# A change to a kernel

A Trainium2 kernel in Tile for eight cores. Each change is traced through the code before it is run; then its result is given, and at the end why.

## The inputs

From the reference program:

~~~python
kernel_name = 'mk_adj_preln_d2_adj_128_656e69'
~~~

The reference program's inputs, by name, type and shape, before any split over the cores:

~~~text
x: bfloat16 [16, 1024, 128]
adj: bfloat16 [16, 1024, 1024]
nodemask: bfloat16 [16, 1024]
L0_gnn_weight: bfloat16 [4, 128, 128]
L0_gnn_w_ih: bfloat16 [4, 384, 128]
L0_gnn_w_hh: bfloat16 [4, 384, 128]
L0_gnn_b_ih: bfloat16 [4, 384]
L0_gnn_b_hh: bfloat16 [4, 384]
L1_gnn_W: bfloat16 [4, 128, 128]
L1_gnn_b: bfloat16 [4, 128]
L1_gnn_gamma: bfloat16 [4, 128]
L1_gnn_beta: bfloat16 [4, 128]
~~~

## The kernel

This version passes the check below.

~~~python
from concourse import mybir
from concourse.libnrt import (
    PhysicalAddress,
    get_dma_mask_from_physical,
    logical_to_physical_core_id,
)
BF = mybir.dt.bfloat16
F32 = mybir.dt.float32
ACT = mybir.ActivationFunctionType
ALU = mybir.AluOpType
EPS = 1e-5
NTOT = 16384.0
def input_shard_spec():
    c = ("core_a", "core_b", "hbm")
    return {"x": (c, None, None), "adj": (c, None, None), "nodemask": (c, None)}
def kernel(tc, ins, outs):
    nc = tc.nc
    out = outs[0]
    x, adj, nodemask = ins["x"], ins["adj"], ins["nodemask"]
    v, s_, pe, gp, sp = nc.vector, nc.scalar, nc.tensor, nc.gpsimd, nc.sync
    with (
        tc.sbuf_pool(name="const", bufs=1) as cp,
        tc.sbuf_pool(name="work", bufs=2) as wp,
        tc.sbuf_pool(name="state", bufs=4) as hp,
        tc.tile_pool(name="dram", bufs=1, space=mybir_dram()) as dp,
        tc.psum_pool(name="psA", bufs=2) as psA,
        tc.psum_pool(name="psG", bufs=1) as psG,
        tc.psum_pool(name="psT", bufs=2) as psT,
    ):
        E = mybir.EngineType
        xs = [cp.tile([128, 8, 128], BF, name=f"x{b}") for b in range(2)]
        xr = [cp.tile([128, 8, 128], BF, name=f"xr{b}") for b in range(2)]
        A = [cp.tile([128, 8, 1024], BF, name=f"A{b}") for b in range(2)]
        AT = [cp.tile([128, 8, 1024], BF, name=f"AT{b}") for b in range(2)]
        wn = [cp.tile([128, 3, 128], BF, name=f"wn{j}") for j in range(2)]
        w0n = cp.tile([128, 128], BF, name="w0n")
        rows = cp.tile([36, 128], BF, name="rows")
        wT = {nm: cp.tile([128, 4, 384], BF, name=f"{nm}T") for nm in ("w_ih", "w_hh")}
        W0T = cp.tile([128, 4, 128], BF, name="W0T")
        W1 = cp.tile([128, 4, 128], BF, name="W1")
        bbc = cp.tile([128, 384], BF, name="bbc")
        maskb = cp.tile([128, 2, 1024], BF, name="maskb")
        def load_x(b):
            for h in range(2):
                sp.dma_start(
                    out=xs[b][:, h * 4 : h * 4 + 4, :],
                    in_=x[b, h * 512 : (h + 1) * 512, :].rearrange("(k p) c -> p k c", p=128),
                )
        def load_A(b, hf, k):
            sp.dma_start(
                out=A[b][:, k : k + 4, hf * 512 : (hf + 1) * 512],
                in_=adj[b, k * 128 : (k + 4) * 128, hf * 512 : (hf + 1) * 512].rearrange("(k p) n -> p k n", p=128),
            )
        def load_AT(i):
            sp.dma_start(out=AT[i // 8][:, i % 8, :],
                         in_=adj[i // 8, :, (i % 8) * 128 : (i % 8 + 1) * 128], transpose=True)
        with tc.manual_schedule(engines={E.SP}):
            load_x(0)
            load_A(0, 0, 0)
            sp.dma_start(out=wn[0][:], in_=ins["L0_gnn_w_ih"][0].rearrange("(g p) d -> p g d", p=128))
            sp.dma_start(out=w0n[:], in_=ins["L0_gnn_weight"][0])
            sp.dma_start(out=wn[1][:], in_=ins["L0_gnn_w_hh"][0].rearrange("(g p) d -> p g d", p=128))
            load_A(0, 0, 4)
            load_x(1)
            load_A(0, 1, 0)
            load_A(0, 1, 4)
            for hf in range(2):
                for k in (0, 4):
                    load_A(1, hf, k)
        ident = cp.tile([128, 128], BF, name="ident")
        identf = cp.tile([128, 128], F32, name="identf")
        ones = cp.tile([128, 128], F32, name="ones")
        gp.memset(ones[:], 1.0)
        gp.affine_select(out=identf[:], in_=ones[:], compare_op=ALU.is_equal, fill=0.0, base=0,
                         pattern=[[-1, 128]], channel_multiplier=1)
        gp.dma_start(out=rows[0:12, :], in_=ins["L0_gnn_b_ih"][:, :].rearrange("l (g p) -> (l g) p", p=128))
        gp.dma_start(out=rows[12:24, :], in_=ins["L0_gnn_b_hh"][:, :].rearrange("l (g p) -> (l g) p", p=128))
        gp.dma_start(out=rows[24:28, :], in_=ins["L1_gnn_gamma"][:, :])
        gp.dma_start(out=rows[28:32, :], in_=ins["L1_gnn_beta"][:, :])
        gp.dma_start(out=rows[32:36, :], in_=ins["L1_gnn_b"][:, :])
        mhalf = cp.tile([128, 4], F32, name="mhalf")
        gp.memset(mhalf[:], -0.5)
        epsT = cp.tile([128, 1], F32, name="epsT")
        v.memset(epsT[:], EPS)
        dummy = cp.tile([128, 1], F32, name="dummy")
        dummy2 = cp.tile([128, 1], F32, name="dummy2")
        al = [cp.tile([128, 8, 12 if i == 3 else 8], F32, name=f"al{i}") for i in range(4)]
        gp.memset(al[3][:], 0.0)
        hNt = [[cp.tile([128, 8, 132], BF, name=f"hN{b}{j}") for j in range(2)] for b in range(2)]
        for b in range(2):
            for j in range(2):
                gp.memset(hNt[b][j][:, :, 128:129], 1.0)
        def gq(q):
            return A[q // 2][:].rearrange("p k n -> p (k n)")[:, (q % 2) * 3584 : (q % 2 + 1) * 3584].rearrange(
                "p (r e) -> p r e", r=7
            )
        class LN:
            def __init__(self, src, dst4, use_sqrt, ndve, late=False):
                self.late = late
                self.src, self.dst, self.use_sqrt, self.nact = src, dst4, use_sqrt, 4 - ndve
                self.mv = wp.tile([128, 4, 2], F32, name="lnmv")
                self.rs = wp.tile([128, 4], F32, name="lnrs")
                self.nm = wp.tile([128, 4], F32, name="lnnm")
            def stats(self):
                st = wp.tile([128, 4, 6], F32, name="lnst")
                for k in range(4):
                    v.bn_stats(out=st[:, k, :], in_=self.src(k))
                for k in range(4):
                    v.bn_aggr(out=self.mv[:, k, :], in_=st[:, k, :])
                if not self.late:
                    self.stats2()
            def stats2(self):
                if self.use_sqrt:
                    self.sd = wp.tile([128, 4], F32, name="lnsd")
                    s_.activation(self.sd[:], self.mv[:, :, 1], ACT.Sqrt, bias=epsT[:])
                else:
                    v.tensor_scalar(self.rs[:], self.mv[:, :, 1], EPS, None, ALU.add)
                    gp.tensor_tensor(self.rs[:], self.rs[:], mhalf[:], ALU.pow)
            def scale(self):
                if self.use_sqrt:
                    v.reciprocal(self.rs[:], self.sd[:])
                v.scalar_tensor_tensor(out=self.nm[:], in0=self.mv[:, :, 0], scalar=-1.0, in1=self.rs[:],
                                       op0=ALU.mult, op1=ALU.mult)
            def apply(self):
                rs, nm, na = self.rs, self.nm, self.nact
                for k in range(na):
                    s_.activation(self.dst[:, k, :], self.src(k), ACT.Relu, bias=nm[:, k : k + 1], scale=rs[:, k : k + 1])
                for k in range(na, 4):
                    v.tensor_scalar(self.dst[:, k, :], self.src(k), rs[:, k : k + 1], nm[:, k : k + 1], ALU.mult, ALU.add)
                if na < 4:
                    v.tensor_scalar(self.dst[:, na:, :], self.dst[:, na:, :], 0.0, None, ALU.max)
        def a_mm(p, lhs, rhs, hf, ks):
            for k in ks:
                pe.matmul(p[:], lhs[:, k, 0:128], rhs[:, k, hf * 512 : (hf + 1) * 512], start=(k == 0), stop=(k == 7))
        hT = [None, None]
        hNd = [None, None]
        cols = cp.tile([128, 36], F32, name="cols")
        brz = cp.tile([128, 12], F32, name="brz")
        nb = cp.tile([128, 384], BF, name="nb")
        weff = cp.tile([128, 4, 384], BF, name="weff")
        hz = [cp.tile([128, 1024], BF, name=f"hz{b}") for b in range(2)]
        nz = [cp.tile([128, 1024], BF, name=f"nz{b}") for b in range(2)]
        hmT = [cp.tile([128, 1024], BF, name=f"hmT{b}") for b in range(2)]
        hN = [hNt[0][0], hNt[1][0]]
        degc = cp.tile([128, 16], F32, name="degc")
        degb = cp.tile([128, 2048], F32, name="degb")
        def make_weff(l):
            p = psT.tile([128, 512], F32, name="pt")
            pe.matmul(p[:, 0:384], W0T[:, l, :], wT["w_ih"][:, l, :], start=True, stop=True)
            s_.copy(weff[:, l, :], p[:, 0:384])
        def input_ln(b, ndve):
            hNd[b] = hp.tile([128, 8, 128], BF, name=f"hNd{b}", bufs=2)
            return [LN(lambda k, h=h: xs[b][:, h * 4 + k, :], hNd[b][:, h * 4 : h * 4 + 4, :], b == 0, ndve[h])
                    for h in range(2)]
        def input_T(b, h, evac):
            if b == 0:
                p = psT.tile([128, 512], F32, name="pt")
            else:
                p = psG.tile([128, 512], F32, name=("px", "ph")[h])
            for kk in range(4):
                pe.matmul(p[:, kk * 128 : (kk + 1) * 128], hNd[b][:, h * 4 + kk, :], ident[:], start=True, stop=True)
            evac(hT[b][:, h * 512 : (h + 1) * 512], p[:])
        def weights0(j):
            nm = ("w_ih", "w_hh")[j]
            p = psG.tile([128, 512], F32, name=("pr", "pz")[j])
            for g in range(3):
                pe.matmul(p[:, g * 128 : (g + 1) * 128], wn[j][:, g, :], ident[:], start=True, stop=True)
            if j == 0:
                pe.matmul(p[:, 384:512], w0n[:], ident[:], start=True, stop=True)
                s_.copy(W0T[:, 0, :], p[:, 384:512])
            (s_.copy if j == 0 else v.tensor_copy)(wT[nm][:, 0, :], p[:, 0:384])
        def biases():
            if True:
                pc = psT.tile([128, 512], F32, name="pt")
                pe.matmul(pc[:, 0:36], rows[:], ident[0:36, 0:36], start=True, stop=True)
                s_.copy(cols[:], pc[:, 0:36])
                v.tensor_add(brz[:], cols[:, 0:12], cols[:, 12:24])
        class Gate:
            def __init__(self, b, l, hf, mT, hnew, hNnew):
                self.b, self.l, self.hf, self.mT, self.hnew, self.hNnew = b, l, hf, mT, hnew, hNnew
                self.sl = slice(hf * 512, (hf + 1) * 512)
                self.h = hT[b]
            def mm(self):
                wi, wh = weff[:, self.l, :], wT["w_hh"][:, self.l, :]
                h, sl, mT = self.h, self.sl, self.mT
                self.pr = psG.tile([128, 512], F32, name="pr")
                self.pz = psG.tile([128, 512], F32, name="pz")
                if self.hf == 1 and self.b == 1 and self.l == 3:
                    self.px = psA.tile([128, 512], F32, name="pa")
                    self.ph = psA.tile([128, 512], F32, name="pa")
                elif self.hf == 0:
                    self.px = psG.tile([128, 512], F32, name="px")
                    self.ph = psG.tile([128, 512], F32, name="ph")
                else:
                    self.px = psT.tile([128, 512], F32, name="pt")
                    self.ph = psT.tile([128, 512], F32, name="pt")
                pe.matmul(self.pr[:], wh[:, 0:128], h[:, sl], start=True, stop=False)
                pe.matmul(self.pr[:], wi[:, 0:128], mT[:], start=False, stop=True)
                pe.matmul(self.ph[:], wh[:, 256:384], h[:, sl], start=True, stop=True)
                pe.matmul(self.px[:], wi[:, 256:384], mT[:], start=True, stop=True)
                pe.matmul(self.pz[:], wh[:, 128:256], h[:, sl], start=True, stop=False)
                pe.matmul(self.pz[:], wi[:, 128:256], mT[:], start=False, stop=True)
            def r(self):
                l = self.l
                self.rt = wp.tile([128, 512], BF, name="r")
                s_.activation(self.rt[:], self.pr[:], ACT.Sigmoid, bias=brz[:, l * 3 : l * 3 + 1])
            def t(self):
                l = self.l
                self.tt = wp.tile([128, 512], F32, name="t")
                v.scalar_tensor_tensor(out=self.tt[:], in0=self.ph[:], scalar=cols[:, 12 + l * 3 + 2 : 12 + l * 3 + 3],
                                       in1=self.rt[:], op0=ALU.add, op1=ALU.mult)
                v.tensor_add(self.tt[:], self.tt[:], self.px[:])
            def z(self):
                l = self.l
                self.zt = wp.tile([128, 512], BF, name="z")
                s_.activation(self.zt[:], self.pz[:], ACT.Sigmoid, bias=brz[:, l * 3 + 1 : l * 3 + 2])
            def n(self):
                l = self.l
                self.nt = wp.tile([128, 512], BF, name="n")
                s_.activation(self.nt[:], self.tt[:], ACT.Tanh, bias=cols[:, l * 3 + 2 : l * 3 + 3])
            def blend(self):
                b, sl, n, hf = self.b, self.sl, self.nt, self.hf
                d = wp.tile([128, 512], BF, name="d")
                v.tensor_sub(d[:], self.h[:, sl], n[:])
                v.tensor_mul(d[:], self.zt[:], d[:])
                v.tensor_add(self.hnew[:, sl], n[:], d[:])
                sp.dma_start(out=self.hNnew[:, hf * 4 : hf * 4 + 4, :], in_=self.hnew[:, sl], transpose=True)
            def pre(self, e=v):
                b, sl = self.b, self.sl
                zm = wp.tile([128, 512], BF, name="zm")
                self.c = wp.tile([128, 512], BF, name="cm")
                e.tensor_tensor(zm[:], self.zt[:], maskb[:, b, sl], ALU.mult)
                e.tensor_tensor(hz[b][:, sl], self.h[:, sl], zm[:], ALU.mult)
                e.tensor_tensor(self.c[:], maskb[:, b, sl], zm[:], ALU.subtract)
            def post(self):
                v.tensor_mul(nz[self.b][:, self.sl], self.nt[:], self.c[:])
        def bnd_T(b, hf):
            p = psT.tile([128, 512], F32, name="pt")
            pe.matmul(p[:], ident[:], xs[b][:, hf * 4 : hf * 4 + 4, :].rearrange("p k c -> p (k c)"), start=True, stop=False)
            for src in (hz, nz):
                for kk in range(4):
                    k = hf * 4 + kk
                    pe.matmul(p[:, kk * 128 : (kk + 1) * 128], src[b][:, k * 128 : (k + 1) * 128], ident[:],
                              start=False, stop=(src is nz and kk == 3))
            return LN(lambda k: p[:, k * 128 : (k + 1) * 128], hN[b][:, hf * 4 : hf * 4 + 4, 0:128], b == 1,
                      4 if b == 0 and hf == 1 else 0, b == 1)
        def rowsum(i, on_act):
            b, k = i // 8, i % 8
            if on_act:
                junk = wp.tile([128, 1024], BF, name="junka")
                s_.activation(junk[:], A[b][:, k, :], ACT.Copy, scale=-1.0, accum_out=degc[:, i : i + 1])
            else:
                junk = wp.tile([128, 1024], BF, name="junk")
                v.tensor_scalar(junk[:], A[b][:, k, :], -1.0, 0.0, ALU.mult, ALU.add, accum_out=degc[:, i : i + 1])
        def deg_finish():
            pd = psT.tile([128, 512], F32, name="pt")
            pe.matmul(pd[0:16, 0:128], degc[:], identf[:], start=True, stop=True)
            degr = cp.tile([16, 128], F32, name="degr")
            v.tensor_copy(degr[:], pd[0:16, 0:128])
            degd = dp.tile([16, 128], F32, name="degd")
            sp.dma_start(out=degd[:], in_=degr[:])
            sp.dma_start(out=degb[:], in_=degd[:].flatten().partition_broadcast(128))
        def evac_m(hf, p):
            m = wp.tile([128, 512], BF, name=f"mT{hf}")
            s_.copy(m[:], p[:])
            return m
        def step(b, l, nsum, nAT, hooks={}, pas=None):
            hook = lambda nm: hooks[nm]() if nm in hooks else None
            if pas is not None:
                m0 = evac_m(0, pas[0])
                a_mm(pas[1], hNd[b], A[b], 1, range(8))
            else:
                pas = [psA.tile([128, 512], F32, name="pa") for _ in range(2)]
                a_mm(pas[0], hNd[b], A[b], 0, range(8))
                m0 = evac_m(0, pas[0])
                if nsum > 0:
                    rowsum(cnt[0], True)
                    cnt[0] += 1
                a_mm(pas[1], hNd[b], A[b], 1, range(4))
                if b == 0:
                    make_weff(l)
                hook("m")
                hook("a")
                a_mm(pas[1], hNd[b], A[b], 1, range(4, 7))
                hook("a2")
                a_mm(pas[1], hNd[b], A[b], 1, [7])
            hnew = hNnew = None
            if l < 3:
                hnew = hp.tile([128, 1024], BF, name=f"hT{b}", bufs=2)
                hNnew = hp.tile([128, 8, 128], BF, name=f"hNd{b}", bufs=2)
            g0 = Gate(b, l, 0, m0, hnew, hNnew)
            g0.mm()
            m1 = evac_m(1, pas[1])
            hook("g0")
            g1 = Gate(b, l, 1, m1, hnew, hNnew)
            g0.r()
            g0.z()
            hook("t0")
            g0.t()
            if l == 3:
                g1.mm()
                if b == 0:
                    g0.pre()
                g1.r()
                hook("z0")
                if b == 1:
                    g0.pre(gp)
                g1.t()
                g0.n()
                hook("n0")
                g1.z()
                g0.post()
                g1.n()
                g1.pre()
                g1.post()
                for j in range(nsum - 1):
                    rowsum(cnt[0], False)
                    cnt[0] += 1
                return
            g1.mm()
            g1.r()
            hook("t1")
            g1.t()
            g0.n()
            g1.z()
            hook("n0")
            g0.blend()
            g1.n()
            hook("n1")
            g1.blend()
            for j in range(nsum - 1 if l > 0 else nsum):
                rowsum(cnt[0], False)
                cnt[0] += 1
            for _ in range(nAT):
                load_AT(cnt[1])
                cnt[1] += 1
            if l < 3:
                hT[b] = hnew
                hNd[b] = hNnew
        cnt = [0, 0]
        with tc.manual_schedule(engines={E.PE, E.Activation, E.DVE, E.SP, E.Pool}):
            wz = cp.tile([128, 512], BF, name="wz")
            v.memset(wz[:], 0.0)
            pw = psG.tile([128, 512], F32, name="ph")
            for _ in range(12):
                pe.matmul(pw[:], wz[:, 0:128], wz[:], start=True, stop=True)
            v.tensor_copy(ident[:], identf[:])
            pas = [psA.tile([128, 512], F32, name="pa") for _ in range(2)]
            lns = input_ln(0, (2, 4))
            hT[0] = hp.tile([128, 1024], BF, name="hT0", bufs=2)
            lns[0].stats()
            lns[0].scale()
            lns[0].apply()
            a_mm(pas[0], hNd[0], A[0], 0, range(4))
            lns[1].stats()
            input_T(0, 0, s_.copy)
            weights0(0)
            s_.activation(dummy[:], W0T[:, 0, 0:1], ACT.Sigmoid, scale=0.0)
            lns[1].scale()
            lns[1].apply()
            weights0(1)
            make_weff(0)
            a_mm(pas[0], hNd[0], A[0], 0, range(4, 8))
            m0 = evac_m(0, pas[0])
            lns = input_ln(1, (2, 2))
            lns[0].stats()
            input_T(0, 1, v.tensor_copy)
            biases()
            hnew = hp.tile([128, 1024], BF, name="hT0", bufs=2)
            hNnew = hp.tile([128, 8, 128], BF, name="hNd0", bufs=2)
            g0 = Gate(0, 0, 0, m0, hnew, hNnew)
            g0.mm()
            lns[1].stats()
            g0.r()
            g0.z()
            lns[0].scale()
            lns[0].apply()
            g0.t()
            a_mm(pas[1], hNd[0], A[0], 1, range(8))
            m1 = evac_m(1, pas[1])
            pas = [psA.tile([128, 512], F32, name="pa") for _ in range(2)]
            a_mm(pas[0], hNd[1], A[1], 0, range(4))
            g0.n()
            lns[1].scale()
            lns[1].apply()
            g1 = Gate(0, 0, 1, m1, hnew, hNnew)
            g1.mm()
            g1.r()
            g0.blend()
            sp.dma_start(out=W0T[:, 1:4, :].rearrange("d l c -> d (l c)"),
                         in_=ins["L0_gnn_weight"][1:4].rearrange("l c d -> (l c) d"), transpose=True)
            for j, nm in enumerate(("w_ih", "w_hh")):
                sp.dma_start(out=wT[nm][:, 1:4, :].rearrange("d l g -> d (l g)"),
                             in_=ins["L0_gnn_" + nm][1:4].rearrange("l g d -> (l g) d"), transpose=True)
                if j == 0:
                    g1.t()
                    g1.z()
                    g1.n()
                    hT[1] = hp.tile([128, 1024], BF, name="hT1", bufs=2)
                    for h in range(2):
                        input_T(1, h, v.tensor_copy)
                    a_mm(pas[0], hNd[1], A[1], 0, range(4, 8))
                    g1.blend()
            hT[0], hNd[0] = hnew, hNnew
            for b in range(2):
                sp.dma_start(out=xr[b][:].rearrange("p (h k) c -> p h k c", h=2), in_=x[b].rearrange("(h p k) c -> p h k c", h=2, k=4))
            for b in range(2):
                sp.dma_start(out=maskb[:, b, :], in_=nodemask[b, :].partition_broadcast(128))
            sp.dma_start(out=W1[:], in_=ins["L1_gnn_W"][:, :, :].rearrange("l c d -> c l d"))
            sp.dma_start(out=bbc[:], in_=ins["L1_gnn_b"][0:3, :].flatten().partition_broadcast(128))
            step(1, 0, 3, 3, pas=pas)
            v.tensor_scalar(nb[:], bbc[:], -1.0, None, ALU.mult)
            step(0, 1, 3, 3)
            step(1, 1, 3, 3)
            step(0, 2, 3, 3)
            step(1, 2, 3, 4)
            step(0, 3, 1, 0)
            bl = [None, None]
            def b0():
                bl[0] = bnd_T(0, 0)
                bl[0].stats()
            def b01():
                bl[1] = bnd_T(0, 1)
            def b1():
                bl[1].stats()
            def b2():
                bl[0].scale()
                bl[1].scale()
                bl[0].apply()
            def b3():
                bl[1].apply()
            step(1, 3, 0, 0, {"m": deg_finish, "a": b0, "a2": b01, "t0": b1, "z0": b2, "n0": b3})
            gp.tensor_copy(dummy2[:], al[3][:, 0, 0:1])
        with tc.collective(replica_groups=[list(range(8))], shared_outs=[t[:] for t in al] + [A[0][:], A[1][:]], sems=20) as cc:
            def hm_final(b, h):
                sl = slice(h * 512, (h + 1) * 512)
                v.scalar_tensor_tensor(out=hmT[b][:, sl], in0=hz[b][:, sl], scalar=cols[:, 31:32], in1=nz[b][:, sl],
                                       op0=ALU.add, op1=ALU.add)
            def exchange(i, st, mid=None):
                inc = cc.remote_dma_broadcast_einops(al[i][:], st[:], remote_sem=cc.sems[i], repeat="R p f -> S p R f")
                cc.wait_inc(cc.sems[i], inc, acquire=[al[i][:]])
                if mid is not None:
                    mid()
                mm = wp.tile([128, 2], F32, name="mm")
                v.tensor_reduce(mm[:], al[i][:].rearrange("p r (f q) -> p f r q", f=2), mybir.AxisListType.XY, ALU.add)
                var = wp.tile([128, 1], F32, name="var")
                v.scalar_tensor_tensor(out=var[:], in0=mm[:, 0:1], scalar=mm[:, 0:1], in1=mm[:, 1:2],
                                       op0=ALU.mult, op1=ALU.subtract)
                v.tensor_scalar(var[:], var[:], -1.0 / (NTOT * NTOT), 0.0, ALU.mult, ALU.max)
                sd = wp.tile([128, 1], F32, name="sd")
                s_.activation(sd[:], var[:], ACT.Sqrt, bias=epsT[:])
                mean = wp.tile([128, 1], F32, name="mean")
                v.tensor_scalar(mean[:], mm[:, 0:1], 1.0 / NTOT, None, ALU.mult)
                s = wp.tile([128, 1], F32, name="sS")
                v.reciprocal(s[:], sd[:])
                v.tensor_mul(s[:], s[:], cols[:, 24 + i : 25 + i])
                if i == 3:
                    return s, mean
                nt = wp.tile([128, 1], F32, name="nT")
                v.scalar_tensor_tensor(out=nt[:], in0=mean[:], scalar=s[:], in1=cols[:, 28 + i : 29 + i],
                                       op0=ALU.mult, op1=ALU.subtract)
                return s, nt
            def finish_uT(b, hf, p, st):
                u = wp.tile([128, 512], BF, name=f"u{b}{hf}")
                if st is None:
                    (s_.copy if b == 0 or hf == 0 else v.tensor_copy)(u[:], p[:])
                else:
                    s, tps = st
                    tp = tps[b * 2 + hf]
                    v.scalar_tensor_tensor(out=u[:], in0=p[:], scalar=s[:], in1=tp[:], op0=ALU.mult, op1=ALU.add)
                return u
            def gram(b, pg):
                for k in range(8):
                    pe.matmul(pg[:, 0:129], hN[b][:, k, 0:128], hN[b][:, k, 0:129],
                              start=(b == 0 and k == 0), stop=(b == 1 and k == 7))
            def emit_W(b, i, us, mid=None):
                dst = hNt[b][(i + 1) % 2]
                for hf in range(2):
                    if hf == 1 and mid is not None:
                        mid()
                    if b == 0 and i == 0:
                        p = psG.tile([128, 512], F32, name=("pr", "pz")[hf])
                    else:
                        p = psT.tile([128, 512], F32, name="pt")
                    for kk in range(4):
                        pe.matmul(p[:, kk * 128 : (kk + 1) * 128], us[hf][:, kk * 128 : (kk + 1) * 128], W1[:, i, :],
                                  start=True, stop=True)
                    v.tensor_tensor(
                        out=dst[:, hf * 4 : hf * 4 + 4, 0:128],
                        in0=p[:].rearrange("p (k c) -> p k c", k=4),
                        in1=nb[:, i * 128 : (i + 1) * 128].unsqueeze(1).to_broadcast([128, 4, 128]),
                        op=ALU.max,
                    )
                hN[b] = dst
            st3 = cp.tile([128, 12], F32, name="st3")
            h3 = [cp.tile([128, 1024], BF, name=f"h3{b}") for b in range(2)]
            def emit_W3(j, b, c0, n, u):
                hs = h3[b][:, c0 : c0 + n]
                p = psT.tile([128, 512], F32, name="pt") if j % 2 == 0 else psA.tile([128, 512], F32, name="pa")
                pe.matmul(p[:, 0:n], W1[:, 3, :], u, start=True, stop=True)
                s_.activation(hs, p[:, 0:n], ACT.Relu, bias=cols[:, 35:36], accum_out=st3[:, j : j + 1])
                return j, hs, n
            def square3(a, on_act=False):
                j, hs, n = a
                if on_act:
                    sj = wp.tile([128, 512], BF, name="sja")
                    s_.activation(sj[:, 0:n], hs, ACT.Square, scale=NTOT**0.5, accum_out=st3[:, 6 + j : 7 + j])
                    return
                sj = wp.tile([128, 512], BF, name="sj")
                v.scalar_tensor_tensor(out=sj[:, 0:n], in0=hs, scalar=NTOT, in1=hs, op0=ALU.mult, op1=ALU.mult,
                                       accum_out=st3[:, 6 + j : 7 + j])
            with tc.manual_schedule(engines={E.PE, E.DVE, E.Activation}):
                us = {}
                for i in range(4):
                    sT = None
                    if i == 0:
                        p00 = psG.tile([128, 512], F32, name="px")
                        p01 = psG.tile([128, 512], F32, name="ph")
                        p10 = psA.tile([128, 512], F32, name="pa")
                        p11 = psA.tile([128, 512], F32, name="pa")
                    else:
                        p00 = psA.tile([128, 512], F32, name="pa")
                        p01 = psA.tile([128, 512], F32, name="pa")
                        p10 = psG.tile([128, 512], F32, name="pr")
                        p11 = psG.tile([128, 512], F32, name="pz") if i < 3 else None
                    if i == 0:
                        for k in range(5):
                            a_mm(p00, hN[0], AT[0], 0, [k])
                            a_mm(p01, hN[0], AT[0], 1, [k])
                        s_.activation(dummy[:], hN[0][:, 7, 0:1], ACT.Sqrt, scale=0.0, bias=1.0)
                        q0 = bnd_T(1, 0)
                        q0.stats()
                        a_mm(p00, hN[0], AT[0], 0, range(5, 8))
                        a_mm(p01, hN[0], AT[0], 1, range(5, 8))
                        q1 = bnd_T(1, 1)
                        us[0, 0] = finish_uT(0, 0, p00, None)
                        us[0, 1] = finish_uT(0, 1, p01, None)
                        q0.stats2()
                        q0.scale()
                        q0.apply()
                        q1.stats()
                        q1.stats2()
                        q1.scale()
                        q1.apply()
                        emit_W(0, 0, [us[0, 0], us[0, 1]])
                        for k in range(4):
                            a_mm(p10, hN[1], AT[1], 0, [k])
                            a_mm(p11, hN[1], AT[1], 1, [k])
                        a_mm(p10, hN[1], AT[1], 0, range(4, 8))
                        us[1, 0] = finish_uT(1, 0, p10, None)
                        a_mm(p11, hN[1], AT[1], 1, range(4, 8))
                        us[1, 1] = finish_uT(1, 1, p11, None)
                        continue
                    if i > 0:
                        pg = psG.tile([128, 512], F32, name="ph")
                        gram(0, pg)
                        emit_W(1, i - 1, [us[1, 0], us[1, 1]], lambda: a_mm(p00, hN[0], AT[0], 0, [0]))
                        if i < 3:
                            hm_final(i - 1, 0)
                        a_mm(p00, hN[0], AT[0], 0, range(1, 4))
                        gram(1, pg)
                        st = wp.tile([128, 8], F32, name="st")
                        v.memset(st[:], 0.0)
                        gj = wp.tile([128, 128], F32, name="gj")
                        v.tensor_copy(st[:, 0:1], pg[:, 128:129])
                        v.scalar_tensor_tensor(out=gj[:], in0=pg[:, 0:128], scalar=NTOT, in1=identf[:], op0=ALU.mult,
                                               op1=ALU.mult, accum_out=st[:, 4:5])
                        s, nt = exchange(i - 1, st, (lambda: hm_final(i - 1, 1)) if i < 3 else None)
                        tps = []
                        for q in range(4):
                            tp = wp.tile([128, 512], F32, name="Tp", bufs=4)
                            s_.activation(tp[:], degb[:, q * 512 : (q + 1) * 512], ACT.Copy, scale=nt[:])
                            tps.append(tp)
                        sT = (s, tps)
                        a_mm(p00, hN[0], AT[0], 0, range(4, 8))
                    a_mm(p01, hN[0], AT[0], 1, range(8))
                    us[0, 0] = finish_uT(0, 0, p00, sT)
                    us[0, 1] = finish_uT(0, 1, p01, sT)
                    a_mm(p10, hN[1], AT[1], 0, range(8))
                    if i < 3:
                        us[1, 0] = finish_uT(1, 0, p10, sT)
                    else:
                        u10 = wp.tile([128, 512], BF, name="u10")
                        ut = wp.tile([128, 512], F32, name="ut", bufs=1)
                        s_.activation(ut[:], p10[:], ACT.Copy, scale=s[:])
                        gp.tensor_tensor(u10[:], ut[:], tps[2][:], ALU.add)
                        us[1, 0] = u10
                    if i < 3:
                        a_mm(p11, hN[1], AT[1], 1, range(4))
                        emit_W(0, i, [us[0, 0], us[0, 1]])
                        a_mm(p11, hN[1], AT[1], 1, range(4, 8))
                        us[1, 1] = finish_uT(1, 1, p11, sT)
                        continue
                    u11 = wp.tile([128, 512], BF, name="u11")
                    w = [emit_W3(0, 0, 0, 512, us[0, 0][:]), emit_W3(1, 0, 512, 512, us[0, 1][:])]
                    square3(w[0])
                    pieces = ((0, 256), (256, 384), (384, 512))
                    for j, (c0, c1) in enumerate(pieces):
                        p = psG.tile([128, 512], F32, name=("px", "pz", "pr")[j])
                        for k in range(8):
                            pe.matmul(p[:, 0 : c1 - c0], hN[1][:, k, 0:128], AT[1][:, k, 512 + c0 : 512 + c1],
                                      start=(k == 0), stop=(k == 7))
                        v.scalar_tensor_tensor(out=u11[:, c0:c1], in0=p[:, 0 : c1 - c0], scalar=s[:],
                                               in1=tps[3][:, c0:c1], op0=ALU.mult, op1=ALU.add)
                        if j == 0:
                            square3(w[1], True)
                        if j == 1:
                            w.append(emit_W3(2, 1, 0, 512, us[1, 0][:]))
                    w.append(emit_W3(3, 1, 512, 256, u11[:, 0:256]))
                    square3(w[2])
                    for j in (1, 2):
                        c0, c1 = pieces[j]
                        w.append(emit_W3(3 + j, 1, 512 + c0, c1 - c0, u11[:, c0:c1]))
                    for a in w[3:]:
                        square3(a)
                po = []
                for q, tag in enumerate(("px", "ph", "pr", "pz")):
                    p = psG.tile([128, 512], F32, name=tag)
                    pe.matmul(p[:], ident[:], xr[q // 2][:, (q % 2) * 4 : (q % 2) * 4 + 4, :].rearrange("p k c -> p (k c)"),
                              start=True, stop=False)
                    for kk in range(4):
                        pe.matmul(p[:, kk * 128 : (kk + 1) * 128],
                                  hmT[q // 2][:, (q % 2) * 512 : (q % 2 + 1) * 512].rearrange("c (p k) -> c k p", k=4)[:, kk, :], ident[:],
                                  start=False, stop=False)
                    po.append(p)
                s, mean = exchange(3, st3)
                ys = []
                affs = []
                for q in range(4):
                    aff = wp.tile([128, 512], BF, name="aff", bufs=4)
                    v.tensor_scalar(aff[:], h3[q // 2][:, (q % 2) * 512 : (q % 2 + 1) * 512], mean[:], s[:], ALU.subtract, ALU.mult)
                    affs.append(aff)
                for q in range(4):
                    for kk in range(4):
                        k = (q % 2) * 4 + kk
                        pe.matmul(po[q][:, kk * 128 : (kk + 1) * 128],
                                  affs[q][:].rearrange("c (p k) -> c k p", k=4)[:, kk, :], ident[:],
                                  start=False, stop=(kk == 3))
                    y = cp.tile([128, 512], BF, name=f"y{q}")
                    if q % 2 == 0:
                        s_.copy(y[:], po[q][:])
                    else:
                        v.tensor_copy(y[:], po[q][:])
                    ys.append(y)
            outr = out.rearrange("(r b) (h p k) c -> b h p r k c", b=2, h=2, k=4)
            chunks = [(q, h * 64, h * 64 + 64) for q in range(4) for h in range(2)]
            def store(e, q, p0, p1, r0, r1, src):
                e.dma_start(out=outr[q // 2, q % 2][p0:p1, r0:r1],
                             in_=src.rearrange("p r (k c) -> p r k c", k=4))
            for arm in tc.SwitchCoreId([E.Pool, E.SP, E.Activation]):
                me = arm.logical % 8
                if me == 0:
                    cc.wait_entry_barrier(synchronizes=[A[0][:], A[1][:]])
                    def own(q):
                        store(sp if q < 2 else s_, q, 0, 128, 0, 1, ys[q][:].rearrange("p (r e) -> p r e", r=1))
                    def near(j):
                        q, p0, p1 = chunks[j]
                        cc.wait_inc(cc.sems[4 + j], 48, acquire=[gq(q)[p0:p1, 0:3, :]])
                        store(sp, q, p0, p1, 1, 4, gq(q)[p0:p1, 0:3, :])
                    def far(j):
                        q, p0, p1 = chunks[j]
                        cc.wait_inc(cc.sems[12 + j], 32, acquire=[gq(q)[p0:p1, 3:7, :]])
                        store(s_, q, p0, p1, 4, 8, gq(q)[p0:p1, 3:7, :])
                    for q in range(4):
                        own(q)
                    for j in range(8):
                        near(j)
                        far(j)
                    continue
                tgt = logical_to_physical_core_id(arm.logical - me, arm.node_id_4, trn_type="TRN2")
                pa_ = PhysicalAddress.from_phys(tgt, node_id=arm.node_id_4)
                mask = get_dma_mask_from_physical(arm.pa.phys, tgt)
                for j, (q, p0, p1) in enumerate(chunks):
                    cc.remote_dma(gq(q)[p0:p1, me - 1, :], ys[q][p0:p1, :], remote_sem=cc.sems[(4 if me < 4 else 12) + j],
                                  pid=pa_.pnc, routing_id=pa_.rid, dma_engine_mask=mask)
def mybir_dram():
    import concourse.bass as bass
    return bass.MemoryType.DRAM
~~~

## The check

Each version is built for the chip and then run in the instruction-level simulator with its race detector on. The run must end, and the outputs must be finite and agree with the reference within bounds. A version can fail by a data race, a semaphore race, a deadlock, NaN or inf, wrong values, a read of memory that it has not written, or a refusal by the build. The simulator fills memory that was never written with NaN and refuses most reads of bytes that still belong to an earlier tile. Tile gives a tile its slot at its first write; tiles of one tag take their slots in the order in which the code first writes them, while other ready work may be reordered; a deadlock over slots is found when the kernel is built.

## Change 1, to the kernel above

~~~diff
--- before.py
+++ after.py
@@ -44,12 +44,12 @@
             for h in range(2):
                 sp.dma_start(
                     out=xs[b][:, h * 4 : h * 4 + 4, :],
-                    in_=x[b, h * 512 : (h + 1) * 512, :].rearrange("(k p) c -> p k c", p=128),
+                    in_=x[b, h * 512 : (h + 1) * 512, :].rearrange("(p k) c -> p k c", k=4),
                 )
         def load_A(b, hf, k):
             sp.dma_start(
                 out=A[b][:, k : k + 4, hf * 512 : (hf + 1) * 512],
-                in_=adj[b, k * 128 : (k + 4) * 128, hf * 512 : (hf + 1) * 512].rearrange("(k p) n -> p k n", p=128),
+                in_=adj[b, k * 128 : (k + 4) * 128, hf * 512 : (hf + 1) * 512].rearrange("(p k) n -> p k n", k=4),
             )
         def load_AT(i):
             sp.dma_start(out=AT[i // 8][:, i % 8, :],
@@ -57,12 +57,12 @@
         with tc.manual_schedule(engines={E.SP}):
             load_x(0)
             load_A(0, 0, 0)
-            sp.dma_start(out=wn[0][:], in_=ins["L0_gnn_w_ih"][0].rearrange("(g p) d -> p g d", p=128))
+            sp.dma_start(out=wn[0][:], in_=ins["L0_gnn_w_ih"][0].rearrange("(p g) d -> p g d", g=3))
             sp.dma_start(out=w0n[:], in_=ins["L0_gnn_weight"][0])
-            sp.dma_start(out=wn[1][:], in_=ins["L0_gnn_w_hh"][0].rearrange("(g p) d -> p g d", p=128))
+            sp.dma_start(out=wn[1][:], in_=ins["L0_gnn_w_hh"][0].rearrange("(p g) d -> p g d", g=3))
+            load_A(0, 1, 0)
             load_A(0, 0, 4)
             load_x(1)
-            load_A(0, 1, 0)
             load_A(0, 1, 4)
             for hf in range(2):
                 for k in (0, 4):
@@ -99,14 +99,18 @@
                 self.late = late
                 self.src, self.dst, self.use_sqrt, self.nact = src, dst4, use_sqrt, 4 - ndve
                 self.mv = wp.tile([128, 4, 2], F32, name="lnmv")
+                self.st = wp.tile([128, 4, 6], F32, name="lnst")
                 self.rs = wp.tile([128, 4], F32, name="lnrs")
                 self.nm = wp.tile([128, 4], F32, name="lnnm")
+            def bn(self, ks):
+                for k in ks:
+                    v.bn_stats(out=self.st[:, k, :], in_=self.src(k))
             def stats(self):
-                st = wp.tile([128, 4, 6], F32, name="lnst")
+                self.bn(range(4))
+                self.aggr()
+            def aggr(self):
                 for k in range(4):
-                    v.bn_stats(out=st[:, k, :], in_=self.src(k))
-                for k in range(4):
-                    v.bn_aggr(out=self.mv[:, k, :], in_=st[:, k, :])
+                    v.bn_aggr(out=self.mv[:, k, :], in_=self.st[:, k, :])
                 if not self.late:
                     self.stats2()
             def stats2(self):
@@ -168,7 +172,8 @@
             if j == 0:
                 pe.matmul(p[:, 384:512], w0n[:], ident[:], start=True, stop=True)
                 s_.copy(W0T[:, 0, :], p[:, 384:512])
-            (s_.copy if j == 0 else v.tensor_copy)(wT[nm][:, 0, :], p[:, 0:384])
+            (s_.copy if j == 0 else v.tensor_copy)(wT[nm][:, 0, :].rearrange("d (p g) -> d g p", g=3),
+                                                   p[:, 0:384].rearrange("d (g p) -> d g p", g=3))
         def biases():
             if True:
                 pc = psT.tile([128, 512], F32, name="pt")
@@ -182,7 +187,10 @@
                 self.h = hT[b]
             def mm(self):
                 wi, wh = weff[:, self.l, :], wT["w_hh"][:, self.l, :]
-                h, sl, mT = self.h, self.sl, self.mT
+                mT = self.mT
+                hv = self.h[:, self.sl]
+                if self.l == 3:
+                    hv = hv.rearrange("c (k p) -> c p k", k=4)
                 self.pr = psG.tile([128, 512], F32, name="pr")
                 self.pz = psG.tile([128, 512], F32, name="pz")
                 if self.hf == 1 and self.b == 1 and self.l == 3:
@@ -194,11 +202,11 @@
                 else:
                     self.px = psT.tile([128, 512], F32, name="pt")
                     self.ph = psT.tile([128, 512], F32, name="pt")
-                pe.matmul(self.pr[:], wh[:, 0:128], h[:, sl], start=True, stop=False)
+                pe.matmul(self.pr[:], wh[:, 0:128], hv, start=True, stop=False)
                 pe.matmul(self.pr[:], wi[:, 0:128], mT[:], start=False, stop=True)
-                pe.matmul(self.ph[:], wh[:, 256:384], h[:, sl], start=True, stop=True)
+                pe.matmul(self.ph[:], wh[:, 256:384], hv, start=True, stop=True)
                 pe.matmul(self.px[:], wi[:, 256:384], mT[:], start=True, stop=True)
-                pe.matmul(self.pz[:], wh[:, 128:256], h[:, sl], start=True, stop=False)
+                pe.matmul(self.pz[:], wh[:, 128:256], hv, start=True, stop=False)
                 pe.matmul(self.pz[:], wi[:, 128:256], mT[:], start=False, stop=True)
             def r(self):
                 l = self.l
@@ -230,13 +238,14 @@
                 zm = wp.tile([128, 512], BF, name="zm")
                 self.c = wp.tile([128, 512], BF, name="cm")
                 e.tensor_tensor(zm[:], self.zt[:], maskb[:, b, sl], ALU.mult)
-                e.tensor_tensor(hz[b][:, sl], self.h[:, sl], zm[:], ALU.mult)
+                nat = lambda t: t.rearrange("c (p k) -> c p k", k=4)
+                e.tensor_tensor(nat(hz[b][:, sl]), self.h[:, sl].rearrange("c (k p) -> c p k", k=4), nat(zm[:]), ALU.mult)
                 e.tensor_tensor(self.c[:], maskb[:, b, sl], zm[:], ALU.subtract)
             def post(self):
                 v.tensor_mul(nz[self.b][:, self.sl], self.nt[:], self.c[:])
         def bnd_T(b, hf):
             p = psT.tile([128, 512], F32, name="pt")
-            pe.matmul(p[:], ident[:], xs[b][:, hf * 4 : hf * 4 + 4, :].rearrange("p k c -> p (k c)"), start=True, stop=False)
+            pe.matmul(p[:], ident[:], xr[b][:, hf * 4 : hf * 4 + 4, :].rearrange("p k c -> p (k c)"), start=True, stop=False)
             for src in (hz, nz):
                 for kk in range(4):
                     k = hf * 4 + kk
@@ -253,16 +262,15 @@
                 junk = wp.tile([128, 1024], BF, name="junk")
                 v.tensor_scalar(junk[:], A[b][:, k, :], -1.0, 0.0, ALU.mult, ALU.add, accum_out=degc[:, i : i + 1])
         def deg_finish():
-            pd = psT.tile([128, 512], F32, name="pt")
-            pe.matmul(pd[0:16, 0:128], degc[:], identf[:], start=True, stop=True)
-            degr = cp.tile([16, 128], F32, name="degr")
-            v.tensor_copy(degr[:], pd[0:16, 0:128])
-            degd = dp.tile([16, 128], F32, name="degd")
-            sp.dma_start(out=degd[:], in_=degr[:])
-            sp.dma_start(out=degb[:], in_=degd[:].flatten().partition_broadcast(128))
-        def evac_m(hf, p):
+            degd = dp.tile([2048], F32, name="degd")
+            sp.dma_start(out=degd[:].rearrange("(g p k) -> p g k", g=4, k=4), in_=degc[:].rearrange("p (g k) -> p g k", k=4))
+            sp.dma_start(out=degb[:], in_=degd[:].partition_broadcast(128))
+        def evac_m(hf, p, l=0):
             m = wp.tile([128, 512], BF, name=f"mT{hf}")
-            s_.copy(m[:], p[:])
+            if l == 3:
+                s_.copy(m[:], p[:])
+            else:
+                s_.copy(m[:].rearrange("c (k p) -> c k p", k=4), p[:].rearrange("c (p k) -> c k p", k=4))
             return m
         def step(b, l, nsum, nAT, hooks={}, pas=None):
             hook = lambda nm: hooks[nm]() if nm in hooks else None
@@ -272,7 +280,7 @@
             else:
                 pas = [psA.tile([128, 512], F32, name="pa") for _ in range(2)]
                 a_mm(pas[0], hNd[b], A[b], 0, range(8))
-                m0 = evac_m(0, pas[0])
+                m0 = evac_m(0, pas[0], l)
                 if nsum > 0:
                     rowsum(cnt[0], True)
                     cnt[0] += 1
@@ -290,7 +298,7 @@
                 hNnew = hp.tile([128, 8, 128], BF, name=f"hNd{b}", bufs=2)
             g0 = Gate(b, l, 0, m0, hnew, hNnew)
             g0.mm()
-            m1 = evac_m(1, pas[1])
+            m1 = evac_m(1, pas[1], l)
             hook("g0")
             g1 = Gate(b, l, 1, m1, hnew, hNnew)
             g0.r()
@@ -349,16 +357,19 @@
             lns = input_ln(0, (2, 4))
             hT[0] = hp.tile([128, 1024], BF, name="hT0", bufs=2)
             lns[0].stats()
+            lns[1].bn([0, 1])
             lns[0].scale()
             lns[0].apply()
             a_mm(pas[0], hNd[0], A[0], 0, range(4))
-            lns[1].stats()
+            lns[1].bn([2, 3])
+            lns[1].aggr()
+            weights0(0)
             input_T(0, 0, s_.copy)
-            weights0(0)
             s_.activation(dummy[:], W0T[:, 0, 0:1], ACT.Sigmoid, scale=0.0)
+            weights0(1)
             lns[1].scale()
             lns[1].apply()
-            weights0(1)
+            a_mm(pas[1], hNd[0], A[0], 1, range(4))
             make_weff(0)
             a_mm(pas[0], hNd[0], A[0], 0, range(4, 8))
             m0 = evac_m(0, pas[0])
@@ -376,7 +387,7 @@
             lns[0].scale()
             lns[0].apply()
             g0.t()
-            a_mm(pas[1], hNd[0], A[0], 1, range(8))
+            a_mm(pas[1], hNd[0], A[0], 1, range(4, 8))
             m1 = evac_m(1, pas[1])
             pas = [psA.tile([128, 512], F32, name="pa") for _ in range(2)]
             a_mm(pas[0], hNd[1], A[1], 0, range(4))
@@ -403,7 +414,7 @@
                     g1.blend()
             hT[0], hNd[0] = hnew, hNnew
             for b in range(2):
-                sp.dma_start(out=xr[b][:].rearrange("p (h k) c -> p h k c", h=2), in_=x[b].rearrange("(h p k) c -> p h k c", h=2, k=4))
+                sp.dma_start(out=xr[b][:].rearrange("p (h k) c -> p h k c", h=2), in_=x[b].rearrange("(h k p) c -> p h k c", h=2, k=4))
             for b in range(2):
                 sp.dma_start(out=maskb[:, b, :], in_=nodemask[b, :].partition_broadcast(128))
             sp.dma_start(out=W1[:], in_=ins["L1_gnn_W"][:, :, :].rearrange("l c d -> c l d"))
@@ -616,7 +627,7 @@
                 po = []
                 for q, tag in enumerate(("px", "ph", "pr", "pz")):
                     p = psG.tile([128, 512], F32, name=tag)
-                    pe.matmul(p[:], ident[:], xr[q // 2][:, (q % 2) * 4 : (q % 2) * 4 + 4, :].rearrange("p k c -> p (k c)"),
+                    pe.matmul(p[:], ident[:], xs[q // 2][:, (q % 2) * 4 : (q % 2) * 4 + 4, :].rearrange("p k c -> p (k c)"),
                               start=True, stop=False)
                     for kk in range(4):
                         pe.matmul(p[:, kk * 128 : (kk + 1) * 128],
~~~

### Trace

1. The hunks in order.
 - `load_x` and `load_A` change the row-to-partition map to `"(p k)"`, k=4, in `xs` and `A`.
 - `wn[0]` and `wn[1]` use `"(p g)"`, and `load_A(0, 1, 0)` moves ahead of `load_A(0, 0, 4)` on SP.
 - `LN` allocates `lnst` in `__init__`, and `stats` splits into `bn` and `aggr`.
 - `weights0` evacuates into `wT` with a permuting view.
 - `Gate.mm` reads `hv`, a 3-D view when l is 3.
 - `pre` writes `hz` through `nat`.
 - `bnd_T` reads `xr` instead of `xs`.
 - `deg_finish` drops `pd` and `degr`. `degd` becomes `[2048]`, written straight from `degc`.
 - `evac_m` permutes for l<3, and `step` passes `l`.
 - The prologue is reordered, and `pas[1]` is split into 0..3 and 4..7.
 - The `xr` load becomes `"(h k p)"`, and `po` reads `xs`.

2. Row map of `xs` and `A`. For half h, `xs[b][p, 4h+kk]` holds node 512h+4p+kk. For `load_A(b, hf, 4)`, the rows start at 512, so `A[b][p, 4+kk, n]` is adj row 512+4p+kk. With p=0, kk=1 both give node 513; with p=127, kk=3 both give 1023. `hNd` is LN of `xs` slot by slot, so `lhs[:, k, 0:128]` and `rhs[:, k, ...]` in `a_mm` contract the same node. The columns n stay natural, so the PSUM message is in natural order.

3. Does the gate mix orders for l<3? `input_T` places block kk at columns 512h+128kk+p, which is node 512h+4p+kk. `evac_m` writes `m` at 128k+p from `p` at 4p+k. Column 128 of `m` gets PSUM column 1 and column 128 of `hT` is node 1. Column 511 gets 511 in both. The calls that leave `l` at its default are the two in the prologue (layer 0) and `evac_m(0, pas[0])` under `pas is not None`, used only by `step(1, 0, ...)`. `blend` keeps this permuted order in `hnew`. Its DMA transpose gives `hNnew[p, 4hf+kk]` = column 128kk+p, the order `A` needs.

4. Layer 3. `evac_m` with l=3 copies plainly, so `mT` is natural. `hv` is `"c (k p) -> c p k"`: stream position 4p+k reads column 128k+p, which is node 4p+k. Hence `pr`, `pz`, `ph` and `px` are natural. Both calls in `step` that can meet layer 3 pass `l`, and none of the four uses of `h` in `mm` was missed (three matmuls read `hv`).

5. Is the 3-D moving operand legal against a flat `self.pr[:]`? It has 128 partitions from dim 0 and later dims 128 by 4, so 512 elements, one bank. Steps are 1 and 128 bf16 elements inside the 1024-element row, so it does not leave its tensor. The Trainium skill's SBUF page allows later dims as element steps along the partition. Whether the builder insists on equal ranks is not in the printed lines; the element counts agree. This remains a small build risk.

6. `pre` in layer 3. `zt` and `maskb` are natural, so `zm` is natural. The `hz` view `[c, p, k]` is column 4p+k; the h view reads 128k+p; the `zm` view reads 4p+k. All name the same node and all have shape [128,128,4]. `self.c`, `nt` and `nz` are natural without change. For b=1, hf=0 the engine is Pool with SBUF operands only, so it needs no PSUM access. `blend`, which would have mixed permuted h with natural n, is not called when l is 3.

7. `bnd_T`. `hz` and `nz` blocks k*128.. transpose to node 128k+p. The residual must be natural: `x[b].rearrange("(h k p) c -> p h k c")` gives node 512h+128k+p in `xr` slot 4h+k. They match. `xr` is written before `step(1, 0, ...)` in code order, and the first `bnd_T` comes inside `step(1, 3, ...)`, so the dependency is a tracked read after write. `AT` chunks are transposed columns i%8 in natural order, matching `hN`.

8. Output residual. `hmT` is natural and is taken as `"c (p k) -> c k p"`, so partition p slot kk is node 4p+kk within the half. `xs[q // 2]` slot (q%2)*4+kk is that same node. `outr` stores `(h p k)`. `xs` lies in the bufs=1 pool `const` under its own name, nothing else writes it, and it is not in `shared_outs`.

9. Degrees. `rowsum` writes `degc[p, 8b+k]` for node 1024b+512(k//4)+4p+k%4. With g=2b+k//4 the DRAM index is 512g+4p+k%4. Example: i=15, p=127 gives 1536+508+3=2047. `degb` columns are therefore natural, as `Tp` slices need. Are all 16 columns filled? Counts are 3+3+3+3+3=15, and `step(0, 3, 1, 0)` adds one on Activation, so 16, all before `deg_finish`. Both DMA sides are p by 4 by 4 in fp32 with a contiguous last dim. The two DMAs sit on SP, which does not order completion. The second reads the tracked tile `degd`, so it gets a wait on the first one's semaphore. A 1-D DRAM tile has no partition need; its `partition_broadcast` matches the 1-D `nodemask[b, :]` use in form. The builder's rule for such a tile is not printed.

10. Weights. `wn[j][p, g]` is row 3p+g; the matmul puts it at PSUM column 128g+p; the evacuation view sends it to `wT` column 3p+g. For p=127, g=2 that is 383. Range 0..383 is fully written, and `p[:, 384:512]` is read separately for `W0T`. `make_weff(0)` reads natural gate order.

11. Prologue slots. `lnst` has two slots: `lns[0]` first writes one, `lns[1].bn([0, 1])` the other. The third tile, from `input_ln(1, ...)`, is first written after `lns[0].aggr`. Each `aggr` follows ks 0,1,2,3. `lnmv` likewise is written first by `lns[0]`. For `bl[0]`, `bl[1]`, `q0`, `q1` the order of first writes equals the order of stats, each released by its `bn_aggr`.

12. Prologue queues. PE runs `pas[0]` 0..3, weights0(0), input_T, weights0(1), `pas[1]` 0..3, make_weff, `pas[0]` 4..7. DVE's copy in weights0(1) precedes `lns[1].apply`; it needs only PE work that depends on `lns[0].apply`, `wn` and `ident`, so no cycle forms. Activation does the sqrt of `lns[1]` before the `W0T` copy, also without a cycle. `pas[1]` 0..3 needs `load_A(0, 1, 0)` and `hNd[0]` slots 0..3.

13. Do the two open groups clear each other? Each `pa` tile is 2 KiB, a bank of its own with bufs=2, so `start` at k=0 of `pas[1]` clears only its bank. k=4..7 then accumulates, with stop at 7, before `evac_m(1, pas[1])` and before `pas` is rebound. `hNd[0]` is rebound only later.

14. PSUM tags after removing `pd`: in `step(1, 3)` the two `pt` slots go to `bl[0]` and `bl[1]`, and g1 uses `pa`. No wait went with `pd` that another access relied on, since `degc` is now read by a tracked DMA.

15. Weighing. No misordered node, missing write or slot cycle came out. The riskiest new access is the layer 3 `hv` stream, closed on values by `"c (k p) -> c p k"` against the plain `evac_m`. What remains is possible builder refusal of the mixed-rank matmul or the 1-D DRAM tile. A pass is expected.

Verdict before the run: it passes the check (chance of passing: 88 in 100).

### Result

The version passed the check.

## Why change 1 passed

A near version was refused by the build:

~~~text
AssertionError: matmul: the stationary operand (lhsT) lowers to [[1024, 128], [1, 32], [128, 4]], which must be a [K, M] pattern with exactly one free dimension (got 3 dims including the partition dim); slice or rearrange lhsT so its free dims merge (the compiler back end: "RHS AP can only have one free dimension")
~~~

From that version to this one (the hunks that bear on the fault; 5 others are left out):

~~~diff
--- before.py
+++ after.py
@@ -189,5 +188,8 @@
             def mm(self):
                 wi, wh = weff[:, self.l, :], wT["w_hh"][:, self.l, :]
-                h, sl, mT = self.h, self.sl, self.mT
+                mT = self.mT
+                hv = self.h[:, self.sl]
+                if self.l == 3:
+                    hv = hv.rearrange("c (k p) -> c p k", k=4)
                 self.pr = psG.tile([128, 512], F32, name="pr")
                 self.pz = psG.tile([128, 512], F32, name="pz")
@@ -201,9 +203,9 @@
                     self.px = psT.tile([128, 512], F32, name="pt")
                     self.ph = psT.tile([128, 512], F32, name="pt")
-                pe.matmul(self.pr[:], wh[:, 0:128], h[:, sl], start=True, stop=False)
+                pe.matmul(self.pr[:], wh[:, 0:128], hv, start=True, stop=False)
                 pe.matmul(self.pr[:], wi[:, 0:128], mT[:], start=False, stop=True)
-                pe.matmul(self.ph[:], wh[:, 256:384], h[:, sl], start=True, stop=True)
+                pe.matmul(self.ph[:], wh[:, 256:384], hv, start=True, stop=True)
                 pe.matmul(self.px[:], wi[:, 256:384], mT[:], start=True, stop=True)
-                pe.matmul(self.pz[:], wh[:, 128:256], h[:, sl], start=True, stop=False)
+                pe.matmul(self.pz[:], wh[:, 128:256], hv, start=True, stop=False)
                 pe.matmul(self.pz[:], wi[:, 128:256], mT[:], start=False, stop=True)
             def r(self):
@@ -236,7 +238,8 @@
                 zm = wp.tile([128, 512], BF, name="zm")
                 self.c = wp.tile([128, 512], BF, name="cm")
-                e.tensor_tensor(zm[:], self.zt[:], maskp[:, b, sl], ALU.mult)
-                e.tensor_tensor(hz[b][:, sl], self.h[:, sl], zm[:], ALU.mult)
-                e.tensor_tensor(self.c[:], maskp[:, b, sl], zm[:], ALU.subtract)
+                e.tensor_tensor(zm[:], self.zt[:], maskb[:, b, sl], ALU.mult)
+                nat = lambda t: t.rearrange("c (p k) -> c p k", k=4)
+                e.tensor_tensor(nat(hz[b][:, sl]), self.h[:, sl].rearrange("c (k p) -> c p k", k=4), nat(zm[:]), ALU.mult)
+                e.tensor_tensor(self.c[:], maskb[:, b, sl], zm[:], ALU.subtract)
             def post(self):
                 v.tensor_mul(nz[self.b][:, self.sl], self.nt[:], self.c[:])
@@ -246,6 +249,6 @@
             for src in (hz, nz):
                 for kk in range(4):
-                    blk = src[b][:, hf * 512 : (hf + 1) * 512].rearrange("c (k i p) -> c i p k", k=4, i=4)[:, kk]
-                    pe.matmul(p[:, kk * 128 : (kk + 1) * 128], blk, ident[:],
+                    k = hf * 4 + kk
+                    pe.matmul(p[:, kk * 128 : (kk + 1) * 128], src[b][:, k * 128 : (k + 1) * 128], ident[:],
                               start=False, stop=(src is nz and kk == 3))
             return LN(lambda k: p[:, k * 128 : (k + 1) * 128], hN[b][:, hf * 4 : hf * 4 + 4, 0:128], b == 1,
@@ -263,7 +266,10 @@
             sp.dma_start(out=degd[:].rearrange("(g p k) -> p g k", g=4, k=4), in_=degc[:].rearrange("p (g k) -> p g k", k=4))
             sp.dma_start(out=degb[:], in_=degd[:].partition_broadcast(128))
-        def evac_m(hf, p):
+        def evac_m(hf, p, l=0):
             m = wp.tile([128, 512], BF, name=f"mT{hf}")
-            s_.copy(m[:].rearrange("c (k p) -> c k p", k=4), p[:].rearrange("c (p k) -> c k p", k=4))
+            if l == 3:
+                s_.copy(m[:], p[:])
+            else:
+                s_.copy(m[:].rearrange("c (k p) -> c k p", k=4), p[:].rearrange("c (p k) -> c k p", k=4))
             return m
         def step(b, l, nsum, nAT, hooks={}, pas=None):
~~~

The easiest place to break is where the permuted node order is turned back to natural for layer 3. The near version turned it back in `bnd_T`, with `blk` as the stationary matmul operand. Its message prints that stationary pattern, `[[1024, 128], [1, 32], [128, 4]]`: 32 elements of step 1 and 4 of step 128, two free dimensions that cannot merge. The rule comes from the message: lhsT takes exactly one free dimension.

The passing version moves the reordering to operands that may have two free dimensions. `hv.rearrange("c (k p) -> c p k", k=4)` is the moving operand of three matmuls, and `nat(hz[b][:, sl])` is a `tensor_tensor` view. With the plain `s_.copy(m[:], p[:])` for l == 3, `hz` and `nz` are natural. `src[b][:, k * 128 : (k + 1) * 128]` is then one free dimension of 128 at step 1. In the output stage, `.rearrange("c (p k) -> c k p", k=4)[:, kk, :]` also leaves one, 128 at step 4.

The values hold because stream position 4p+k of `hv` reads column 128k+p, which holds node 4p+k. Both residual loads match: `xr` natural for `bnd_T`, `xs` as 4p+kk for the output. The build refusal stopped the near version, so its values are not run.

On a chip. No chip run of this version is shown, and a pass in the simulator leaves that open.

The trace in hindsight. The forecast was right. Steps 4, 6 and 7 decided it: `hv`, `hz` and `xr` all reach natural order. Step 4 is false in "none of the four uses of `h` in `mm` was missed": the old `mm` used `h[:, sl]` in three matmuls, and all three now read `hv`. Step 12's "only" is too narrow: the PE work queued ahead of the `weights0(1)` copy also needs the `load_A(0, 0, 0)` data and `w0n`, though these are loads and add no cycle. The result settles step 5's doubt about a 3-D moving operand against a flat output, and step 9's about the one-dimensional `degd` tile; both rested on builder rules not printed. The trace checked node order at the stationary operands but never counted their free dimensions, the limit the near version broke.

To carry over. When a change permutes columns that later feed a matmul, count the free dimensions of each stationary operand after its rearrange; it must merge to one, while in this kernel the moving operand was accepted with two.
